# A change to a kernel

A Trainium2 kernel in Tile for eight cores. Each change is traced through the code before it is run; then its result is given, and at the end why.

## The inputs

From the reference program:

~~~python
kernel_name = 'mk_conv_attn_hybrid_d2_conv_nhwc768_r4_7e7bc7'
~~~

The reference program's inputs, by name, type and shape, before any split over the cores:

~~~text
x: bfloat16 [8, 32, 32, 192]
L0_conv_qkv_w: bfloat16 [192, 576]
L0_conv_qkv_b: bfloat16 [576]
L0_conv_proj_w: bfloat16 [192, 192]
L0_conv_proj_b: bfloat16 [192]
L0_conv_rel_pos_h: bfloat16 [63, 16]
L0_conv_rel_pos_w: bfloat16 [63, 16]
L1_attn_Wq: bfloat16 [192, 192]
L1_attn_bq: bfloat16 [192]
L1_attn_Wk: bfloat16 [192, 192]
L1_attn_bk: bfloat16 [192]
L1_attn_Wv: bfloat16 [192, 192]
L1_attn_bv: bfloat16 [192]
L1_ffn_W1: bfloat16 [16, 192, 192]
L1_ffn_b1: bfloat16 [16, 192]
L1_ffn_W2: bfloat16 [16, 192, 192]
L1_ffn_b2: bfloat16 [16, 192]
L1_ffn_Wg: bfloat16 [16, 192]
L1_ffn_bg: bfloat16 [16]
~~~

## The kernel

This version passes the check below. Parts that the changes do not touch are left out, as marked.

~~~python
import ml_dtypes
import numpy as np
from contextlib import ExitStack
import concourse.bass as bass
from concourse import mybir
from concourse.kernels.custom_comms.mesh import tile_mesh_allgather_device
BF = mybir.dt.bfloat16
F32 = mybir.dt.float32
U32 = mybir.dt.uint32
ACTF = mybir.ActivationFunctionType
OP = mybir.AluOpType
def input_shard_spec():
    return {"x": (("core_a", "core_b", "hbm"), None, None, None)}
def consts_np():
    c = {}
    c["ident"] = np.eye(128)
    oha = np.zeros((128, 8, 128))
    for kt in range(8):
        for q in range(128):
            m = (q % 4) * 4 + kt % 4
            for j in range(4):
                oha[32 * j + 16 + m, kt, q] = 1.0
    c["oha"] = oha.reshape(128, 1024)
    ohb = np.zeros((128, 128))
# ... lines 25 to 28 left out
    ea = np.zeros((63, 8, 4, 2, 16))
    for tt in range(8):
# ... lines 31 to 36 left out
    eb = np.zeros((63, 32, 32))
# ... lines 38 to 48 left out
GROUP = [list(range(8))]
PRIO = 120
def kernel(tc, ins, outs):
    nc = tc.nc
    V, S, G, T, SY = nc.vector, nc.scalar, nc.gpsimd, nc.tensor, nc.sync
# ... lines 54 to 56 left out
    with ExitStack() as es:
        cp = es.enter_context(tc.sbuf_pool(name="const", bufs=1))
        big = es.enter_context(tc.sbuf_pool(name="big", bufs=1))
        wk = es.enter_context(tc.sbuf_pool(name="work", bufs=2))
        pp = es.enter_context(tc.sbuf_pool(name="pp", bufs=5))
        scp = es.enter_context(tc.psum_pool(name="scp", bufs=1))
        up = es.enter_context(tc.psum_pool(name="up", bufs=1))
        mp = es.enter_context(tc.psum_pool(name="mp", bufs=1))
        dp = es.enter_context(tc.tile_pool(name="dp", bufs=1, space=bass.MemoryType.DRAM))
        def sb(name, shape, dt=BF, tag=None):
            return big.tile(shape, dt, name=name, tag=tag or name)
        def m32(name="m"):
            return mp.tile([128, 512], F32, tag="m", name=name)
        def m16(name="mb"):
            return mp.tile([128, 1024], BF, tag="m", name=name)
        xsb = sb("xsb", [128, 8, 192])
        xv = x[0].rearrange("h w c -> (h w) c").rearrange("(p t) c -> p t c", p=128)
        def const(name, shape):
            arr = cnp[name].astype(ml_dtypes.bfloat16)
            d = nc.inline_tensor(arr, name="c_" + name)
            t = cp.tile(shape, BF, name="k_" + name)
            return d, t
# ... lines 79 to 81 left out
        S.dma_start(out=xsb[:, 4:8, :], in_=xv[:, 4:8, :])
        relw = sb("relw", [63, 4, 32])
        relh = sb("relh", [63, 4, 32])
        V.memset(relw[:].rearrange("p a b -> p (a b)").bitcast(U32), 0)
        V.memset(relh[:].rearrange("p a b -> p (a b)").bitcast(U32), 0)
        S.dma_start(out=relw[:, :, 0:16], in_=ins["L0_conv_rel_pos_w"][:, :].unsqueeze(1).to_broadcast([63, 4, 16]))
        S.dma_start(out=relh[:, :, 0:16], in_=ins["L0_conv_rel_pos_h"][:, :].unsqueeze(1).to_broadcast([63, 4, 16]))
        eab = sb("eab", [63, 2048], tag="hx")
        ea, eb = eab[:, 0:1024], eab[:, 1024:2048]
# ... lines 91 to 98 left out
        gmA = cp.tile([128, 192], F32, name="gmA")
        gmB = cp.tile([64, 192], F32, name="gmB")
# ... lines 101 to 104 left out
        ohb_d, ohb = const("ohb", [128, 128])
        SY.dma_start(out=ohb[:], in_=ohb_d[:])
        eps5 = cp.tile([128, 1], F32, name="eps5")
        V.memset(eps5[:], 1e-5)
        wtmp = cp.tile([128, 1], F32, name="wtmp")
        S.preload_act_table_set("natural_log_exp_and_others")
        S.activation(wtmp[:], eps5[:], ACTF.Exp)
        ZZ = sb("ZZ", [128, 12288], tag="Z")
        ZA = ZZ[:, 0:8192].rearrange("p (a b c d e) -> p a b c d e", a=8, b=4, c=2, d=4)
        ZB = ZZ[:, 8192:12288].rearrange("p (a b c) -> p a b c", a=32, b=4)
        V.memset(ZZ[:, 8192:12288].bitcast(U32), 0)
        V.memset(ZZ[:, 0:4096].bitcast(U32), 0)
        def pad_alloc(name):
            pa = sb(name + "pA", [128, 3, 4, 32])
            pb = sb(name + "pB", [65, 3, 4, 32])
            G.memset(pa[:].rearrange("p g j c -> p (g j c)").bitcast(U32), 0)
            G.memset(pb[:].rearrange("p g j c -> p (g j c)").bitcast(U32), 0)
            return pa, pb
        def pad_fill(p, a, b, off):
            G.tensor_copy(p[0][:, :, :, 0:16], a[:, off:off + 192].rearrange("p (g j c) -> p g j c", g=3, j=4))
            G.tensor_copy(p[1][:, :, :, 0:16], b[:, off:off + 192].rearrange("p (g j c) -> p g j c", g=3, j=4))
# ... lines 126 to 128 left out
        mhalf = cp.tile([128, 8], F32, name="mhalf")
# ... lines 130 to 135 left out
        KV = sb("KV", [128, 6144], tag="X1")
        Va1 = KV[:, 0:3072].rearrange("p (a b c) -> p a b c", a=8, b=12)
        Ka = KV[:, 3072:6144].rearrange("p (a b) -> p a b", a=3)
        G.memset(Va1, 1.0)
        oTA = sb("oTA", [128, 512])
        oTB = sb("oTB", [65, 512])
        G.memset(oTB[64:65, :], 1.0)
        Va2 = sb("Va2", [128, 8, 12, 32])
        G.memset(Va2[:], 1.0)
        ones1 = cp.tile([1, 128], BF, name="ones1")
        G.memset(ones1[:], 1.0)
        px = scp.tile([128, 2048], F32, tag="sc4", name="px")
        xTA = px[:, 0:512].bitcast(BF)
        xTB = px[:, 512:1024].bitcast(BF)
        for tt in range(8):
            T.transpose(xTA[:, tt * 128:(tt + 1) * 128], xsb[:, tt, 0:128], ident[:])
        for tt in range(8):
            T.transpose(xTB[0:64, tt * 128:(tt + 1) * 128], xsb[:, tt, 128:192], ident[:])
        stA = wk.tile([128, 2, 6], F32, tag="gst", name="gstA")
        stB = wk.tile([128, 2, 6], F32, tag="gst", name="gstB")
        gs = wk.tile([128, 4], F32, tag="gs", name="gs")
        for h in range(2):
            V.bn_stats(stA[:, h, :], xTA[:, h * 512:h * 512 + 512])
        mvA = wk.tile([128, 2], F32, tag="gmv", name="mvA")
        V.bn_aggr(mvA[:], stA[:])
        junk = sb("junk", [64, 1024], tag="res")
        S.activation(junk[:], xTB[0:64, :], ACTF.Copy, accum_out=gs[0:64, 2:3])
        S.activation(junk[:], xTB[0:64, :], ACTF.Square, accum_out=gs[0:64, 3:4])
        V.tensor_copy(gs[:, 0:1], mvA[:, 0:1])
        V.scalar_tensor_tensor(gs[:, 1:2], mvA[:, 0:1], mvA[:, 0:1], mvA[:, 1:2], OP.mult, OP.add)
        V.tensor_scalar(gs[0:64, 2:4], gs[0:64, 2:4], 1.0 / 1024, None, OP.mult)
        gps = up.tile([128, 512], F32, tag="u", name="gps")
        T.matmul(gps[:, 0:2], lhsT=gmA[:, 0:128], rhs=gs[:, 0:2], start=True, stop=False)
        T.matmul(gps[:, 0:2], lhsT=gmB[:, 0:128], rhs=gs[0:64, 2:4], start=False, stop=True)
        T.matmul(gps[0:64, 4:6], lhsT=gmA[:, 128:192], rhs=gs[:, 0:2], start=True, stop=False)
        T.matmul(gps[0:64, 4:6], lhsT=gmB[:, 128:192], rhs=gs[0:64, 2:4], start=False, stop=True)
        def norm_coef(n, ps, nm):
            g = wk.tile([128, 2], F32, tag="ngg", name="ngg" + nm)
            V.tensor_copy(g[0:n, :], ps)
            var = wk.tile([128, 1], F32, tag="ngv", name="ngv" + nm)
            V.scalar_tensor_tensor(var[0:n, :], g[0:n, 0:1], g[0:n, 0:1], g[0:n, 1:2], OP.mult, OP.subtract)
            lv = wk.tile([128, 1], F32, tag="ngl", name="ngl" + nm)
            S.activation(lv[0:n, :], var[0:n, :], ACTF.Ln, scale=-1.0, bias=eps5[0:n, :])
            rs = wk.tile([128, 1], F32, tag="ngr", name="ngr" + nm)
            S.activation(rs[0:n, :], lv[0:n, :], ACTF.Exp, scale=-0.5)
            nb = wk.tile([128, 1], F32, tag="ngb", name="ngb" + nm)
            V.scalar_tensor_tensor(nb[0:n, :], g[0:n, 0:1], -1.0, rs[0:n, :], OP.mult, OP.mult)
            return rs, nb
        rsA, nbA = norm_coef(128, gps[:, 0:2], "A")
        rsB, nbB = norm_coef(64, gps[0:64, 4:6], "B")
        for h in range(2):
            c = slice(h * 512, h * 512 + 512)
            V.tensor_scalar(xnA[:, c], xTA[:, c], rsA[:], nbA[:], OP.mult, OP.add)
            S.activation(xnB[0:64, c], xTB[0:64, c], ACTF.Identity, scale=rsB[0:64, :], bias=nbB[0:64, :])
        def fill_rel():
            mz = px[:, 1024:2048]
            mh = scp.tile([128, 1024], F32, tag="sc2", name="mh")
            for h in range(2):
                T.matmul(mh[:, h * 512:h * 512 + 512], lhsT=relh[:].rearrange("p a b -> p (a b)"), rhs=eb[:, h * 512:h * 512 + 512], start=True, stop=True)
            for h in range(2):
                T.matmul(mz[:, h * 512:h * 512 + 512], lhsT=relw[:].rearrange("p a b -> p (a b)"), rhs=ea[:, h * 512:h * 512 + 512], start=True, stop=True)
            za = ZA.rearrange("p a b c d e -> p (a b c) d e")
            for j in range(4):
                r = slice(32 * j, 32 * j + 32)
                S.copy(ZB[r, :, j, :], mh[r, 0:1024].rearrange("p (a m) -> p a m", m=32))
            for h in range(2):
                for j in range(4):
                    r = slice(32 * j, 32 * j + 32)
                    eng = S.copy if (h == 0 and j % 2 == 0) else V.tensor_copy
                    eng(za[r, h * 32:h * 32 + 32, j, 16:32], mz[r, h * 512:h * 512 + 512].rearrange("p (a m) -> p a m", m=16))
        fill_rel()
        Qa = [[sb("Qa%d%d" % (a, b), [128, 3, 512], tag="Q%d%d" % (a, b)) for b in range(2)] for a in range(2)]
        RW = sb("RW", [128, 3, 1024])
        def proj_T(dst_ps, w, g, sA_, sB_, blk):
            c = slice(blk * 512, blk * 512 + 512)
            T.matmul(dst_ps, lhsT=w[0][:, g].rearrange("p j c -> p (j c)"), rhs=sA_[:, c], start=True, stop=False)
            T.matmul(dst_ps, lhsT=w[1][:, g].rearrange("p j c -> p (j c)"), rhs=sB_[:, c], start=False, stop=True)
        def k1(g, blk):
            ps = m32("k1ps")
            proj_T(ps[:], wk_, g, xnA, xnB, blk)
            c = slice(blk * 512, blk * 512 + 512)
            V.tensor_tensor(Ka[:, g, c], ps[:], oha[:, c], OP.add)
        def q1_parts(g, blk, first=False):
            st = {}
            c = slice(blk * 512, blk * 512 + 512)
            ev = S.copy if first else V.tensor_copy
            def p0():
                ps = m32("q1ps")
                proj_T(ps[:], wq, g, xnA, xnB, blk)
                st["q"] = wk.tile([128, 512], BF, tag="qT", name="qT")
                ev(st["q"][:], ps[:])
            def pa(a):
                qT = st["q"]
                ra = m32("ra")
                for tl in range(4):
                    for cc in range(4):
                        lw = ZA[:, blk * 4 + tl, cc, a].rearrange("p j m -> p (j m)")
                        rq = qT[:, tl * 128:(tl + 1) * 128].rearrange("p (h c) -> p c h", c=4)[:, cc, :]
                        ro = ra[:, tl * 128:(tl + 1) * 128].rearrange("p (h c) -> p c h", c=4)[:, cc, :]
                        T.matmul(ro, lhsT=lw, rhs=rq, start=True, stop=True)
                V.scalar_tensor_tensor(Qa[a][blk][:, g, :], qT[:], 0.25, ra[:], OP.mult, OP.add)
            def pb():
                qT = st["q"]
                rb = m32("rb")
                for qh in range(32):
                    rq = qT[:].rearrange("p (t q) -> p t q", t=4)[:, :, 4 * qh:4 * qh + 4]
                    ro = rb[:].rearrange("p (t q) -> p t q", t=4)[:, :, 4 * qh:4 * qh + 4]
                    T.matmul(ro, lhsT=ZB[:, qh].rearrange("p j m -> p (j m)"), rhs=rq, start=True, stop=True)
                ev(RW[:, g, c], rb[:])
            return [p0, pb, lambda: pa(0), lambda: pa(1)]
        def vproj(dst, sA_, sB_, wvA, wvB, t0):
            ps = m32("vps")
            for u in range(2):
                c = slice((t0 + u) * 128, (t0 + u) * 128 + 128)
                o = ps[:, u * 192:u * 192 + 192]
                T.matmul(o, lhsT=sA_[:, c], rhs=wvA, start=True, stop=False)
                T.matmul(o, lhsT=sB_[:, c], rhs=wvB, start=False, stop=True)
            V.tensor_copy(dst[:, t0:t0 + 2, :, 0:16], ps[:, 0:384].rearrange("p (t h c) -> p t h c", t=2, h=12))
        U_all = {}
        class Stream:
            def __init__(self, scores, scale, av):
                self.scores, self.scale, self.av = scores, scale, av
                self.cur = None
                self.size = 4
                self.hist = []
                self.ready = []
                self.hook = None
            def bank(self, u):
                if self.cur is None:
                    w = self.size
                    self.cur = scp.tile([128, w * 512], F32, tag="sc%d" % w, name="sct")
                    self.pt = pp.tile([128, w * 512], BF, tag="P%d" % w, name="P")
                    self.units = []
                b = len(self.units)
                self.units.append((u, self.cur[:, b * 512:b * 512 + 512], self.pt[:, b * 512:b * 512 + 512]))
                if len(self.units) == self.size:
                    self.flush()
            def flush(self):
                if self.cur is None:
                    return
                w = len(self.units) * 512
                with tc.high_priority(offset=PRIO):
                    self.scores(self.units)
                    S.activation(self.pt[:, 0:w], self.cur[:, 0:w], ACTF.Exp, scale=self.scale)
                self.hist.append(self.units)
                self.cur = None
                self.size = 6 - self.size
                self.emit_av(1)
                if self.hook:
                    self.hook()
            def emit_av(self, keep):
                while len(self.hist) > keep:
                    self.ready += self.hist.pop(0)
                while len(self.ready) >= 4 or (keep == 0 and self.ready):
                    self.av(self.ready[:4])
                    self.ready = self.ready[4:]
            def drain(self):
                self.flush()
                self.emit_av(0)
        class Background:
            def __init__(self):
                self.q = []
                self.credit = 0.0
                self.rate = 0.0
            def add(self, fns, n):
                self.q += list(fns)
                self.rate = len(self.q) / float(max(n, 1))
            def tick(self):
                self.credit += self.rate
                while self.q and self.credit >= 1.0:
                    self.q.pop(0)()
                    self.credit -= 1.0
                if not self.q:
                    self.credit = 0.0
            def flush(self):
                while self.q:
                    self.q.pop(0)()
        bgd = Background()
        rcall = sb("rcall", [128, 192], F32)
        def norm_o(g, n, U, O, rc):
            nt = n // 128
            ub = wk.tile([128, 512], BF, tag="ub", name="ub")
            V.tensor_copy(ub[:, 0:n], U[:, 0:n])
            tp = m16("utp")
            for tl in range(nt):
                T.transpose(tp[:, tl * 128:(tl + 1) * 128], ub[:, tl * 128:(tl + 1) * 128], ident[:])
            tv = tp[:, 0:n].rearrange("p (t j c) -> p t j c", t=nt, j=4)
            r4 = rc.rearrange("p (t j o) -> p t j o", t=nt, j=4)
            V.reciprocal(r4, tv[:, :, :, 16:17])
            V.tensor_tensor(O[:, 0:nt, g * 64:(g + 1) * 64].rearrange("p t (j c) -> p t j c", j=4),
                            tv[:, :, :, 0:16], r4.to_broadcast([128, nt, 4, 16]), OP.mult)
        def make_av(Va, blocks, Os, rc0):
            def av(units):
                for i in range(max(len(u[0][2]) for u in units)):
                    for (u, _, p) in units:
                        g, j, kts, blk = u
                        off, n = blocks[blk]
                        key = (blk, g)
                        if i >= len(kts):
                            continue
                        if key not in U_all:
                            U_all[key] = [up.tile([128, 512], F32, tag="u", name="U"), 0]
                        ent = U_all[key]
                        kt = kts[i]
                        T.matmul(ent[0][32 * j:32 * j + 32, 0:n], lhsT=Va[:, kt, 4 * g + j, :], rhs=p[:, i * n:(i + 1) * n],
                                 start=(kt == 0), stop=(kt == 7))
                        ent[1] += 1
                        if ent[1] == 32:
                            c = rc0 + (off // 128) * 12 + g * 4 * (n // 128)
                            norm_o(g, n, ent[0], Os[blk], rcall[:, c:c + 4 * (n // 128)])
                            del U_all[key]
            return av
        t1 = sb("t1", [128, 8, 192], F32)
        def layernorm(t, tts, dst):
            n = len(tts)
            mv = wk.tile([128, 4, 2], F32, tag="lmv", name="lmv")
            for i, tt in enumerate(tts):
                st = wk.tile([128, 6], F32, tag="lst", name="lst")
                V.bn_stats(st[:], t[:, tt, :])
                V.bn_aggr(mv[:, i, :], st[:])
            ve = wk.tile([128, 4], F32, tag="lve", name="lve")
            V.tensor_scalar(ve[:, 0:n], mv[:, 0:n, 1], 1e-5, None, OP.add)
            rs = wk.tile([128, 4], F32, tag="lrs", name="lrs")
            G.tensor_tensor(rs[:, 0:n], ve[:, 0:n], mhalf[:, 0:n], OP.pow)
            nb = wk.tile([128, 4], F32, tag="lnb", name="lnb")
            V.scalar_tensor_tensor(nb[:, 0:n], mv[:, 0:n, 0], -1.0, rs[:, 0:n], OP.mult, OP.mult)
            for i, tt in enumerate(tts):
                V.tensor_scalar(dst(i), t[:, tt, :], rs[:, i:i + 1], nb[:, i:i + 1], OP.mult, OP.add)
        def to_T(src, dA, dB, co):
            tp = m16("ttp")
            for tl in range(4):
                T.transpose(tp[:, tl * 128:(tl + 1) * 128], src(tl)[:, 0:128], ident[:])
            for tl in range(4):
                T.transpose(tp[0:64, 512 + tl * 128:512 + (tl + 1) * 128], src(tl)[:, 128:192], ident[:])
            c = slice(co, co + 512)
            V.tensor_copy(dA[:, c], tp[:, 0:512])
            V.tensor_copy(dB[0:64, c], tp[0:64, 512:1024])
        W = {}
        tn = {}
        def post1_parts(blk, O):
            st = {}
            def proj(tp):
                ps = m32("pjp")
                for u in range(2):
                    tl = tp * 2 + u
                    c = slice(tl * 128, tl * 128 + 128)
                    o = ps[:, u * 192:u * 192 + 192]
                    T.matmul(o, lhsT=oTA[:, c], rhs=W["pw"][0][:], start=True, stop=False)
                    T.matmul(o, lhsT=oTB[:, c], rhs=W["pw"][1][:], start=False, stop=True)
                t0 = blk * 4 + tp * 2
                V.tensor_tensor(t1[:, t0:t0 + 2, :].rearrange("p a b -> p (a b)"), ps[:, 0:384],
                                xsb[:, t0:t0 + 2, :].rearrange("p a b -> p (a b)"), OP.add)
            def ln():
                st["tn"] = wk.tile([128, 4, 192], BF, tag="tn", name="tn")
                layernorm(t1, [blk * 4 + i for i in range(4)], lambda i: st["tn"][:, i, :])
            def alloc():
                if blk == 0:
                    tn["A"] = sb("tnA", [128, 1024], tag="xnA")
                    tn["B"] = sb("tnB", [65, 1024], tag="xnB")
                    G.memset(tn["B"][64:65, :], 1.0)
                to_T(lambda tl: st["tn"][:, tl, :], tn["A"], tn["B"], blk * 512)
            return [lambda: to_T(lambda tl: O[:, tl, :], oTA, oTB, 0), lambda: proj(0), lambda: proj(1), ln, alloc]
        Q2, K2 = {}, {}
        def qk2_parts(blk):
            def al():
                Q2[blk] = sb("Q2_%d" % blk, [128, 3, 512], tag="Q0%d" % blk)
                K2[blk] = sb("K2_%d" % blk, [128, 3, 512], tag="Q1%d" % blk)
            def one(g, which):
                if not (blk in Q2):
                    al()
                w, d = (W["k2"], K2) if which == "k" else (W["q2"], Q2)
                ps = m32("qk2")
                proj_T(ps[:], w, g, tn["A"], tn["B"], blk)
                V.tensor_copy(d[blk][:, g, :], ps[:])
            r = []
            for g in range(3):
                r.append(lambda g=g: one(g, "k"))
                r.append(lambda g=g: one(g, "q"))
                if g == 0:
                    for tp in range(2):
                        r.append(lambda tp=tp: vproj(Va2, tn["A"], tn["B"], W["v2"][0][:], W["v2"][1][:], blk * 4 + tp * 2))
            return r
        blocks1 = {0: (0, 512), 1: (512, 512)}
        def scores1(units):
            for pas in range(2):
                for (u, o, _) in units:
                    g, j, kts, blk = u
                    kt = kts[0]
                    r = slice(32 * j, 32 * j + 32)
                    if pas == 0:
                        T.matmul(o, lhsT=Ka[r, g, kt * 128:kt * 128 + 128], rhs=Qa[kt // 4][blk][r, g, :], start=True, stop=False)
                    else:
                        T.matmul(o, lhsT=ohb[r, :], rhs=RW[r, g, blk * 512:blk * 512 + 512], start=False, stop=True)
        O1 = {b: wk.tile([128, 4, 192], BF, tag="O", name="O1_%d" % b) for b in range(2)}
        s1 = Stream(scores1, 1.0, make_av(Va1, blocks1, O1, 0))
        s1.hook = bgd.tick
        k1(0, 0)
        for f in q1_parts(0, 0, True):
            f()
        def wload(name, wap, bap):
            a = sb(name + "A", [128, 192])
            b = sb(name + "B", [65, 192])
            SY.dma_start(out=a[:], in_=wap[0:128, :])
            SY.dma_start(out=b[0:64, :], in_=wap[128:192, :])
            SY.dma_start(out=b[64:65, :], in_=bap[:].unsqueeze(0))
            return a, b
        def load_w(n):
            ab = sb(n + "s", [128, 24, 192], tag="X2")
            a, b = ab[:, 0:16, :], ab[:, 16:24, :]
            SY.dma_start(out=a, in_=ins[n][:, 0:128, :].rearrange("e h d -> h e d"))
            for hf in range(2):
                SY.dma_start(out=b[64 * hf:64 * hf + 64, :, :], in_=ins[n][8 * hf:8 * hf + 8, 128:192, :].rearrange("e h d -> h e d"))
            return a, b
        def loads2():
# ... lines 450 to 461 left out
            io_d = nc.inline_tensor(np.tile(np.arange(16, dtype=np.float32), (128, 1)), name="c_iota")
            W["iota"] = cp.tile([128, 16], F32, name="iota16")
# ... lines 464 to 470 left out
        W2p = sb("W2p", [128, 24, 192])
        def wt_parts(key, name, dst):
            def get():
                if key not in W:
                    W[key] = load_w(name)
                return W[key]
            def pA(i0):
                ps = m16("wtp")
                fa = get()[0].rearrange("p e d -> p (e d)")
                for u in range(4):
                    T.transpose(ps[:, u * 128:u * 128 + 128], fa[:, (i0 + u) * 128:(i0 + u + 1) * 128], ident[:])
                V.tensor_copy(dst[:, i0:i0 + 4, 0:128], ps[:, 0:512].rearrange("p (a b) -> p a b", a=4))
            def pB(i0):
                ps = m16("wtp")
                fb = get()[1].rearrange("p e d -> p (e d)")
                for u in range(4):
                    T.transpose(ps[:, u * 128:u * 128 + 128], fb[:, (i0 + u) * 128:(i0 + u + 1) * 128], ident[:])
                V.tensor_copy(dst[:].rearrange("p (hf i) c -> p i hf c", hf=2)[:, i0:i0 + 4, :, 128:192],
                              ps[:, 0:512].rearrange("p (i hf c) -> p i hf c", i=4, hf=2))
            return [lambda i0=i0: pA(i0) for i0 in range(0, 24, 4)] + [lambda i0=i0: pB(i0) for i0 in range(0, 12, 4)]
        wgA = sb("wgA", [128, 16])
        wgB = sb("wgB", [128, 16])
        def wg_trans():
            ps = m16("wgp")
            T.transpose(ps[:, 0:16], W["wg"][:, 0:128], ident[0:16, 0:16])
            T.transpose(ps[:, 16:32], W["wg"][:, 64:192], ident[0:16, 0:16])
            V.tensor_copy(wgA[:], ps[:, 0:16])
            V.tensor_copy(wgB[:], ps[:, 16:32])
        wvA, wvB = w1A[:, 384:576], w1B[:, 384:576]
        vp = [lambda t0=t0: vproj(Va1, xnA, xnB, wvA, wvB, t0) for t0 in (0, 2, 4, 6)]
        wt1 = wt_parts("1s", "L1_ffn_W1", W1p)
        wt2 = wt_parts("2s", "L1_ffn_W2", W2p)
        prep = {
            (0, 0): vp[0:1] + [lambda: k1(0, 1)] + vp[1:] + [lambda: k1(1, 0)] + q1_parts(1, 0) + [lambda: k1(1, 1)],
            (0, 1): [lambda: k1(2, 0)] + q1_parts(2, 0) + [lambda: k1(2, 1)],
            (0, 2): q1_parts(0, 1) + [wg_trans],
            (1, 0): q1_parts(1, 1) + q1_parts(2, 1),
            (1, 1): post1_parts(0, O1[0]),
            (1, 2): qk2_parts(0),
        }
        for blk in range(2):
            for g in range(3):
                bgd.add(prep[(blk, g)], 9)
                for kt in range(8):
                    for j in range(4):
                        s1.bank((g, j, [kt], blk))
        bgd.flush()
        s1.drain()
        for f in post1_parts(1, O1[1]) + qk2_parts(1):
            f()
        blocks2 = {0: (0, 256), 1: (256, 256), 2: (512, 256), 3: (768, 128), 4: (896, 128)}
        def scores2(units):
            for i in range(max(len(u[0][2]) for u in units)):
                for (u, o, _) in units:
                    g, j, kts, blk = u
                    off, n = blocks2[blk]
                    if i >= len(kts):
                        continue
                    kt = kts[i]
                    r = slice(32 * j, 32 * j + 32)
                    k4 = (kt % 4) * 128
                    T.matmul(o[:, i * n:(i + 1) * n], lhsT=K2[kt // 4][r, g, k4:k4 + 128],
                             rhs=Q2[off // 512][r, g, off % 512:off % 512 + n], start=True, stop=True)
        O2 = {b: sb("O2_%d" % b, [128, n // 128, 192]) for b, (_, n) in blocks2.items()}
        s2 = Stream(scores2, float(1.0 / np.sqrt(192.0)), make_av(Va2, blocks2, O2, 96))
        s2.hook = bgd.tick
        res = sb("res", [128, 8, 192], tag="res")
# ... lines 538 to 543 left out
        def ffn(b, last=False):
# ... lines 545 to 549 left out
            def trans3(src, ev):
                tp = m16("t3")
                for i in range(nt):
                    for s, c0 in enumerate((0, 128, 64)):
                        T.transpose(tp[:, s * n + i * 128:s * n + (i + 1) * 128], src(i)[:, c0:c0 + 128], ident[:])
                Sx = wk.tile([128, 3, 256], BF, tag="Sx", name="Sx")
                ev(Sx[:, :, 0:n], tp[:, 0:3 * n].rearrange("p (s t) -> p s t", s=3))
                return Sx
            def mask_mult(tg):
                Sx, M = st["S"], st["M"]
                mT = sb("mT", [128, 8, 3, 256], tag=tg)
                Mv = M[:, :, 0:n].rearrange("p (m two) t -> p m two t", two=2)
                def mul(eng, r, s, par):
                    k = r.stop - r.start
                    eng.tensor_tensor(mT[r, :, s, 0:n], Sx[r, s, 0:n].unsqueeze(1).to_broadcast([k, 8, n]), Mv[r, :, par, :], OP.mult)
                mul(G, slice(0, 64), 1, 0)
                mul(G, slice(64, 128), 1, 1)
                mul(V, slice(0, 128), 0, 0)
                mul(V, slice(0, 128), 2, 1)
                st["mT"] = mT
            def moe(i, Wp, bs):
                ps = m32("moe")
                mT = st["mT"]
                for k in range(24):
                    T.matmul(ps[:, 0:192], lhsT=mT[:, k // 3, k % 3, i * 128:(i + 1) * 128], rhs=Wp[:, k, :], start=(k == 0), stop=False)
                T.matmul(ps[:, 0:192], lhsT=st["maskT"][:, i * 128:(i + 1) * 128], rhs=bs[:], start=False, stop=True)
                return ps
            def load_M():
                M = wk.tile([128, 16, 256], BF, tag="M", name="M", bufs=2)
                d = st["md"]
                ts = d.tensor if hasattr(d, "tensor") else d
                SY.dma_start(out=M[:, :, 0:n], in_=bass.AP(ts, d.offset, [[0, 128], [n, 16], [1, n]]))
                st["M"] = M
            def a0():
                V.tensor_tensor(t1[:, t0:t0 + nt, :], t1[:, t0:t0 + nt, :], O2[b][:], OP.add)
                tx = wk.tile([128, 2, 256], BF, tag="tnx", name="tnx")
                layernorm(t1, tts, lambda i: tx[:, i, 0:192])
                V.tensor_copy(tx[:, 0:nt, 192:256], tx[:, 0:nt, 0:64])
                st["S"] = trans3(lambda i: tx[:, i, :], V.tensor_copy)
            def a1():
# ... lines 590 to 597 left out
                lg = wk.tile([128, 2, 16], F32, tag="lgs", name="lgs")
                V.tensor_copy(lg[:, 0:nt, :].rearrange("p a b -> p (a b)"), lp[:, 0:16 * nt])
                mk = wk.tile([128, 2, 16], BF, tag="mk", name="mk")
                for i in range(nt):
                    mx = wk.tile([128, 8], F32, tag="mx", name="mx")
                    ix = wk.tile([128, 8], U32, tag="ix", name="ix")
                    V.max_with_indices(mx[:], ix[:], lg[:, i, :])
                    xf = wk.tile([128, 1], F32, tag="xf", name="xf")
# ... lines 606 to 610 left out
                maskT = wk.tile([16, 256], BF, tag="maskT%d" % b, name="maskT", bufs=1)
                V.tensor_copy(maskT[:, 0:n], mtp[0:16, 0:n])
                st["maskT"] = maskT
                if last:
                    mb = scp.tile([128, 2048], F32, tag="sc4", name="mb")
                    for e in range(16):
                        T.matmul(mb[:, e * 128:(e + 1) * 128], lhsT=W["sel"][:, e, :], rhs=maskT[:, 0:128], start=True, stop=True)
                    M = wk.tile([128, 16, 256], BF, tag="M", name="M", bufs=2)
# ... lines 619 to 621 left out
                else:
                    d = dp.tile([16, n], BF, tag="md%d" % b, name="md%d" % b)
# ... lines 624 to 626 left out
            def a3(i):
                hp = moe(i, W1p, W["b1"])
                if last:
                    S.activation(hx[:, t0 + i, 0:192], hp[:, 0:192], ACTF.Gelu)
                else:
                    V.tensor_copy(hpre[:, t0 + i, :], hp[:, 0:192])
            def b0():
                G.tensor_copy(hx[:, t0:t0 + nt, 192:256], hx[:, t0:t0 + nt, 0:64])
                st["S"] = trans3(lambda i: hx[:, t0 + i, :], V.tensor_copy)
            def b2(i):
                yp = moe(i, W2p, W["b2"])
                V.tensor_tensor(res[:, t0 + i, :], yp[:, 0:192], t1[:, t0 + i, :], OP.add)
            A = [a0, a1]
            B = [lambda: mask_mult("X1")] + [lambda i=i: a3(i) for i in range(nt)]
            C = [b0, lambda: mask_mult("X2")] + [lambda i=i: b2(i) for i in range(nt)]
            return A, B, C, (load_M if not last else (lambda: None))
        def gelu(t0, t1_):
            S.activation(hx[:, t0:t1_, 0:192], hpre[:, t0:t1_, :], ACTF.Gelu)
        ov = out[:, :, :, :].rearrange("r h w c -> r (h w c)").rearrange("r (p f) -> p r f", p=128)
        def gather(t0, t1_):
            c = slice(t0 * 192, t1_ * 192)
            tile_mesh_allgather_device(tc, every[:, :, c], res[:, t0:t1_, :].rearrange("p t c -> p (t c)"), "R p f -> S p R f",
                                       replica_groups=GROUP)
            SY.dma_start(out=ov[:, :, c], in_=every[:, :, c])
        def merge(*ls):
            r = []
            n = max(len(l) for l in ls)
            for i in range(n):
                for l in ls:
                    if i < len(l):
                        r.append(l[i])
            return r
        def banks(blk, g, kts):
            off, n = blocks2[blk]
            m = 512 // n
            for k0 in range(0, len(kts), m):
                for j in range(4):
                    s2.bank((g, j, kts[k0:k0 + m], blk))
        lo, hi = [0, 1, 2, 3], [4, 5, 6, 7]
        nop = lambda: None
        F = {b: ffn(b, b == 4) for b in range(5)}
        bgd.add(wt1 + wt2, 16)
        banks(0, 0, lo)
        banks(0, 0, hi)
        banks(0, 1, lo + hi)
        banks(0, 2, lo + hi)
        bgd.add(F[0][0] + [nop] * 3 + F[0][1], 14)
        for g in range(3):
            banks(1, g, lo + hi)
        bgd.add(F[1][0] + [nop] * 3 + F[1][1] + [lambda: gelu(0, 4), F[0][3]], 10)
        for g in range(2):
            banks(2, g, lo + hi)
        bgd.add(F[0][2] + [F[1][3]] + F[1][2] + [lambda: gather(0, 4)], 6)
        banks(2, 2, lo + hi)
        bgd.add(F[2][0] + [nop] * 3 + F[2][1], 8)
        for g in range(3):
            banks(3, g, lo + hi)
        bgd.add(F[3][0] + [nop] * 3 + [lambda: gelu(4, 6), F[2][3]] + F[3][1] + F[2][2] + [lambda: gather(4, 6)], 8)
        for g in range(3):
            banks(4, g, lo + hi)
        s2.drain()
        bgd.flush()
        for f in F[4][0]:
            f()
        gelu(6, 7)
        F[3][3]()
        for f in F[4][1] + F[3][2] + F[4][2]:
            f()
        gather(6, 8)
~~~

## The check

Each version is built for the chip and then run in the instruction-level simulator with its race detector on. The run must end, and the outputs must be finite and agree with the reference within bounds. A version can fail by a data race, a semaphore race, a deadlock, NaN or inf, wrong values, a read of memory that it has not written, or a refusal by the build. The simulator fills memory that was never written with NaN and refuses most reads of bytes that still belong to an earlier tile. Tile gives a tile its slot at its first write; tiles of one tag take their slots in the order in which the code first writes them, while other ready work may be reordered; a deadlock over slots is found when the kernel is built.

## Change 1, to the kernel above

~~~diff
--- before.py
+++ after.py
@@ -158,12 +158,14 @@
             V.bn_stats(stA[:, h, :], xTA[:, h * 512:h * 512 + 512])
         mvA = wk.tile([128, 2], F32, tag="gmv", name="mvA")
         V.bn_aggr(mvA[:], stA[:])
-        junk = sb("junk", [64, 1024], tag="res")
-        S.activation(junk[:], xTB[0:64, :], ACTF.Copy, accum_out=gs[0:64, 2:3])
-        S.activation(junk[:], xTB[0:64, :], ACTF.Square, accum_out=gs[0:64, 3:4])
+        for h in range(2):
+            V.bn_stats(stB[0:64, h, :], xTB[0:64, h * 512:h * 512 + 512])
+        mvB = wk.tile([128, 2], F32, tag="gmv", name="mvB")
+        V.bn_aggr(mvB[0:64, :], stB[0:64])
+        V.tensor_copy(gs[0:64, 2:3], mvB[0:64, 0:1])
+        V.scalar_tensor_tensor(gs[0:64, 3:4], mvB[0:64, 0:1], mvB[0:64, 0:1], mvB[0:64, 1:2], OP.mult, OP.add)
         V.tensor_copy(gs[:, 0:1], mvA[:, 0:1])
         V.scalar_tensor_tensor(gs[:, 1:2], mvA[:, 0:1], mvA[:, 0:1], mvA[:, 1:2], OP.mult, OP.add)
-        V.tensor_scalar(gs[0:64, 2:4], gs[0:64, 2:4], 1.0 / 1024, None, OP.mult)
         gps = up.tile([128, 512], F32, tag="u", name="gps")
         T.matmul(gps[:, 0:2], lhsT=gmA[:, 0:128], rhs=gs[:, 0:2], start=True, stop=False)
         T.matmul(gps[:, 0:2], lhsT=gmB[:, 0:128], rhs=gs[0:64, 2:4], start=False, stop=True)
@@ -181,29 +183,32 @@
             nb = wk.tile([128, 1], F32, tag="ngb", name="ngb" + nm)
             V.scalar_tensor_tensor(nb[0:n, :], g[0:n, 0:1], -1.0, rs[0:n, :], OP.mult, OP.mult)
             return rs, nb
+        def fill_rel():
+            zc = sb("zc", [128, 2048], tag="X2")
+            mh = scp.tile([128, 1024], F32, tag="sc2", name="mh")
+            mz = px[:, 1024:2048]
+            for h in range(2):
+                T.matmul(mh[:, h * 512:h * 512 + 512], lhsT=relh[:].rearrange("p a b -> p (a b)"), rhs=eb[:, h * 512:h * 512 + 512], start=True, stop=True)
+            for h in range(2):
+                T.matmul(mz[:, h * 512:h * 512 + 512], lhsT=relw[:].rearrange("p a b -> p (a b)"), rhs=ea[:, h * 512:h * 512 + 512], start=True, stop=True)
+            S.copy(zc[:, 1024:2048], mh[:])
+            S.copy(zc[:, 0:1024], mz)
+            za = ZA.rearrange("p a b c d e -> p (a b c) d e")
+            for j in range(4):
+                r = slice(32 * j, 32 * j + 32)
+                eng = (S.copy if j % 2 else V.tensor_copy)
+                eng(ZB[r, :, j, :], zc[r, 1024:2048].rearrange("p (a m) -> p a m", m=32))
+            for j in range(4):
+                r = slice(32 * j, 32 * j + 32)
+                eng = (S.copy if j % 2 else V.tensor_copy)
+                eng(za[r, :, j, 16:32], zc[r, 0:1024].rearrange("p (a m) -> p a m", m=16))
+        fill_rel()
         rsA, nbA = norm_coef(128, gps[:, 0:2], "A")
         rsB, nbB = norm_coef(64, gps[0:64, 4:6], "B")
         for h in range(2):
             c = slice(h * 512, h * 512 + 512)
             V.tensor_scalar(xnA[:, c], xTA[:, c], rsA[:], nbA[:], OP.mult, OP.add)
             S.activation(xnB[0:64, c], xTB[0:64, c], ACTF.Identity, scale=rsB[0:64, :], bias=nbB[0:64, :])
-        def fill_rel():
-            mz = px[:, 1024:2048]
-            mh = scp.tile([128, 1024], F32, tag="sc2", name="mh")
-            for h in range(2):
-                T.matmul(mh[:, h * 512:h * 512 + 512], lhsT=relh[:].rearrange("p a b -> p (a b)"), rhs=eb[:, h * 512:h * 512 + 512], start=True, stop=True)
-            for h in range(2):
-                T.matmul(mz[:, h * 512:h * 512 + 512], lhsT=relw[:].rearrange("p a b -> p (a b)"), rhs=ea[:, h * 512:h * 512 + 512], start=True, stop=True)
-            za = ZA.rearrange("p a b c d e -> p (a b c) d e")
-            for j in range(4):
-                r = slice(32 * j, 32 * j + 32)
-                S.copy(ZB[r, :, j, :], mh[r, 0:1024].rearrange("p (a m) -> p a m", m=32))
-            for h in range(2):
-                for j in range(4):
-                    r = slice(32 * j, 32 * j + 32)
-                    eng = S.copy if (h == 0 and j % 2 == 0) else V.tensor_copy
-                    eng(za[r, h * 32:h * 32 + 32, j, 16:32], mz[r, h * 512:h * 512 + 512].rearrange("p (a m) -> p a m", m=16))
-        fill_rel()
         Qa = [[sb("Qa%d%d" % (a, b), [128, 3, 512], tag="Q%d%d" % (a, b)) for b in range(2)] for a in range(2)]
         RW = sb("RW", [128, 3, 1024])
         def proj_T(dst_ps, w, g, sA_, sB_, blk):
@@ -280,7 +285,7 @@
                 self.hist.append(self.units)
                 self.cur = None
                 self.size = 6 - self.size
-                self.emit_av(1)
+                self.emit_av(2)
                 if self.hook:
                     self.hook()
             def emit_av(self, keep):
@@ -334,16 +339,28 @@
                         if i >= len(kts):
                             continue
                         if key not in U_all:
-                            U_all[key] = [up.tile([128, 512], F32, tag="u", name="U"), 0]
+                            if n <= 256:
+                                if "U2" not in U_all:
+                                    U_all["U2"] = up.tile([128, 512], F32, tag="u", name="U2")
+                                    U_all["k"] = 0
+                                h = U_all["k"] % 2
+                                U_all["k"] += 1
+                                U_all[key] = [U_all["U2"][:, h * 256:h * 256 + 256], 0]
+                            else:
+                                U_all[key] = [up.tile([128, 512], F32, tag="u", name="U"), 0]
                         ent = U_all[key]
                         kt = kts[i]
                         T.matmul(ent[0][32 * j:32 * j + 32, 0:n], lhsT=Va[:, kt, 4 * g + j, :], rhs=p[:, i * n:(i + 1) * n],
-                                 start=(kt == 0), stop=(kt == 7))
+                                 start=(kt == 0 and not (Va is Va2 and key == (0, 1))), stop=(kt == 7 and not (Va is Va2 and key == (0, 0))))
                         ent[1] += 1
                         if ent[1] == 32:
-                            c = rc0 + (off // 128) * 12 + g * 4 * (n // 128)
-                            norm_o(g, n, ent[0], Os[blk], rcall[:, c:c + 4 * (n // 128)])
-                            del U_all[key]
+                            if Va is Va2 and key == (0, 0):
+                                continue
+                            for k2 in ([(0, 0), key] if Va is Va2 and key == (0, 1) else [key]):
+                                gg = k2[1]
+                                c = rc0 + (off // 128) * 12 + gg * 4 * (n // 128)
+                                norm_o(gg, n, U_all[k2][0], Os[blk], rcall[:, c:c + 4 * (n // 128)])
+                                del U_all[k2]
             return av
         t1 = sb("t1", [128, 8, 192], F32)
         def layernorm(t, tts, dst):
@@ -361,19 +378,23 @@
             V.scalar_tensor_tensor(nb[:, 0:n], mv[:, 0:n, 0], -1.0, rs[:, 0:n], OP.mult, OP.mult)
             for i, tt in enumerate(tts):
                 V.tensor_scalar(dst(i), t[:, tt, :], rs[:, i:i + 1], nb[:, i:i + 1], OP.mult, OP.add)
-        def to_T(src, dA, dB, co):
+        def to_T(src, dA, dB, co, nt):
             tp = m16("ttp")
-            for tl in range(4):
+            n = nt * 128
+            for tl in range(nt):
                 T.transpose(tp[:, tl * 128:(tl + 1) * 128], src(tl)[:, 0:128], ident[:])
-            for tl in range(4):
+            for tl in range(nt):
                 T.transpose(tp[0:64, 512 + tl * 128:512 + (tl + 1) * 128], src(tl)[:, 128:192], ident[:])
-            c = slice(co, co + 512)
-            V.tensor_copy(dA[:, c], tp[:, 0:512])
-            V.tensor_copy(dB[0:64, c], tp[0:64, 512:1024])
+            c = slice(co, co + n)
+            V.tensor_copy(dA[:, c], tp[:, 0:n])
+            V.tensor_copy(dB[0:64, c], tp[0:64, 512:512 + n])
         W = {}
         tn = {}
         def post1_parts(blk, O):
             st = {}
+            off, n = blocks1[blk]
+            nt = n // 128
+            t0 = off // 128
             def proj(tp):
                 ps = m32("pjp")
                 for u in range(2):
@@ -382,51 +403,60 @@
                     o = ps[:, u * 192:u * 192 + 192]
                     T.matmul(o, lhsT=oTA[:, c], rhs=W["pw"][0][:], start=True, stop=False)
                     T.matmul(o, lhsT=oTB[:, c], rhs=W["pw"][1][:], start=False, stop=True)
-                t0 = blk * 4 + tp * 2
-                V.tensor_tensor(t1[:, t0:t0 + 2, :].rearrange("p a b -> p (a b)"), ps[:, 0:384],
-                                xsb[:, t0:t0 + 2, :].rearrange("p a b -> p (a b)"), OP.add)
+                tt = t0 + tp * 2
+                V.tensor_tensor(t1[:, tt:tt + 2, :].rearrange("p a b -> p (a b)"), ps[:, 0:384],
+                                xsb[:, tt:tt + 2, :].rearrange("p a b -> p (a b)"), OP.add)
             def ln():
                 st["tn"] = wk.tile([128, 4, 192], BF, tag="tn", name="tn")
-                layernorm(t1, [blk * 4 + i for i in range(4)], lambda i: st["tn"][:, i, :])
-            def alloc():
+                layernorm(t1, [t0 + i for i in range(nt)], lambda i: st["tn"][:, i, :])
+            def fin():
                 if blk == 0:
                     tn["A"] = sb("tnA", [128, 1024], tag="xnA")
                     tn["B"] = sb("tnB", [65, 1024], tag="xnB")
                     G.memset(tn["B"][64:65, :], 1.0)
-                to_T(lambda tl: st["tn"][:, tl, :], tn["A"], tn["B"], blk * 512)
-            return [lambda: to_T(lambda tl: O[:, tl, :], oTA, oTB, 0), lambda: proj(0), lambda: proj(1), ln, alloc]
+                to_T(lambda tl: st["tn"][:, tl, :], tn["A"], tn["B"], off, nt)
+            return ([lambda: to_T(lambda tl: O[:, tl, :], oTA, oTB, 0, nt)] + [lambda tp=tp: proj(tp) for tp in range(nt // 2)]
+                    + [ln, fin])
         Q2, K2 = {}, {}
         def qk2_parts(blk):
-            def al():
-                Q2[blk] = sb("Q2_%d" % blk, [128, 3, 512], tag="Q0%d" % blk)
-                K2[blk] = sb("K2_%d" % blk, [128, 3, 512], tag="Q1%d" % blk)
+            off, n = blocks1[blk]
+            half = off // 512
             def one(g, which):
-                if not (blk in Q2):
-                    al()
+                if half not in Q2:
+                    Q2[half] = sb("Q2_%d" % half, [128, 3, 512], tag="Q0%d" % half)
+                    K2[half] = sb("K2_%d" % half, [128, 3, 512], tag="Q1%d" % half)
                 w, d = (W["k2"], K2) if which == "k" else (W["q2"], Q2)
                 ps = m32("qk2")
-                proj_T(ps[:], w, g, tn["A"], tn["B"], blk)
-                V.tensor_copy(d[blk][:, g, :], ps[:])
+                c = slice(off, off + n)
+                T.matmul(ps[:, 0:n], lhsT=w[0][:, g].rearrange("p j c -> p (j c)"), rhs=tn["A"][:, c], start=True, stop=False)
+                T.matmul(ps[:, 0:n], lhsT=w[1][:, g].rearrange("p j c -> p (j c)"), rhs=tn["B"][:, c], start=False, stop=True)
+                V.tensor_copy(d[half][:, g, off % 512:off % 512 + n], ps[:, 0:n])
             r = []
             for g in range(3):
                 r.append(lambda g=g: one(g, "k"))
                 r.append(lambda g=g: one(g, "q"))
                 if g == 0:
-                    for tp in range(2):
-                        r.append(lambda tp=tp: vproj(Va2, tn["A"], tn["B"], W["v2"][0][:], W["v2"][1][:], blk * 4 + tp * 2))
+                    for tp in range(n // 256):
+                        r.append(lambda tp=tp: vproj(Va2, tn["A"], tn["B"], W["v2"][0][:], W["v2"][1][:], off // 128 + tp * 2))
             return r
-        blocks1 = {0: (0, 512), 1: (512, 512)}
+        blocks1 = {0: (0, 512), 1: (512, 256), 2: (768, 256)}
         def scores1(units):
-            for pas in range(2):
-                for (u, o, _) in units:
-                    g, j, kts, blk = u
-                    kt = kts[0]
-                    r = slice(32 * j, 32 * j + 32)
-                    if pas == 0:
-                        T.matmul(o, lhsT=Ka[r, g, kt * 128:kt * 128 + 128], rhs=Qa[kt // 4][blk][r, g, :], start=True, stop=False)
-                    else:
-                        T.matmul(o, lhsT=ohb[r, :], rhs=RW[r, g, blk * 512:blk * 512 + 512], start=False, stop=True)
-        O1 = {b: wk.tile([128, 4, 192], BF, tag="O", name="O1_%d" % b) for b in range(2)}
+            for i in range(max(len(u[0][2]) for u in units)):
+                for pas in range(2):
+                    for (u, o, _) in units:
+                        g, j, kts, blk = u
+                        off, n = blocks1[blk]
+                        if i >= len(kts):
+                            continue
+                        kt = kts[i]
+                        r = slice(32 * j, 32 * j + 32)
+                        oo = o[:, i * n:(i + 1) * n]
+                        if pas == 0:
+                            T.matmul(oo, lhsT=Ka[r, g, kt * 128:kt * 128 + 128],
+                                     rhs=Qa[kt // 4][off // 512][r, g, off % 512:off % 512 + n], start=True, stop=False)
+                        else:
+                            T.matmul(oo, lhsT=ohb[r, :], rhs=RW[r, g, off:off + n], start=False, stop=True)
+        O1 = {b: sb("O1_%d" % b, [128, n // 128, 192]) for b, (_, n) in blocks1.items()}
         s1 = Stream(scores1, 1.0, make_av(Va1, blocks1, O1, 0))
         s1.hook = bgd.tick
         k1(0, 0)
@@ -503,20 +533,25 @@
         prep = {
             (0, 0): vp[0:1] + [lambda: k1(0, 1)] + vp[1:] + [lambda: k1(1, 0)] + q1_parts(1, 0) + [lambda: k1(1, 1)],
             (0, 1): [lambda: k1(2, 0)] + q1_parts(2, 0) + [lambda: k1(2, 1)],
-            (0, 2): q1_parts(0, 1) + [wg_trans],
-            (1, 0): q1_parts(1, 1) + q1_parts(2, 1),
+            (0, 2): q1_parts(0, 1) + q1_parts(1, 1),
+            (1, 0): q1_parts(2, 1),
             (1, 1): post1_parts(0, O1[0]),
             (1, 2): qk2_parts(0),
+            (2, 0): post1_parts(1, O1[1]),
+            (2, 1): qk2_parts(1),
+            (2, 2): [],
         }
-        for blk in range(2):
+        for blk in range(3):
+            n = blocks1[blk][1]
+            m = 512 // n
             for g in range(3):
-                bgd.add(prep[(blk, g)], 9)
-                for kt in range(8):
+                bgd.add(prep[(blk, g)], 9 if blk == 0 else 5)
+                for k0 in range(0, 8, m):
                     for j in range(4):
-                        s1.bank((g, j, [kt], blk))
+                        s1.bank((g, j, list(range(k0, k0 + m)), blk))
+        s1.drain()
         bgd.flush()
-        s1.drain()
-        for f in post1_parts(1, O1[1]) + qk2_parts(1):
+        for f in post1_parts(2, O1[2]) + qk2_parts(2) + [wg_trans]:
             f()
         blocks2 = {0: (0, 256), 1: (256, 256), 2: (512, 256), 3: (768, 128), 4: (896, 128)}
         def scores2(units):
@@ -562,8 +597,8 @@
                 def mul(eng, r, s, par):
                     k = r.stop - r.start
                     eng.tensor_tensor(mT[r, :, s, 0:n], Sx[r, s, 0:n].unsqueeze(1).to_broadcast([k, 8, n]), Mv[r, :, par, :], OP.mult)
-                mul(G, slice(0, 64), 1, 0)
-                mul(G, slice(64, 128), 1, 1)
+                mul(V, slice(0, 64), 1, 0)
+                mul(V, slice(64, 128), 1, 1)
                 mul(V, slice(0, 128), 0, 0)
                 mul(V, slice(0, 128), 2, 1)
                 st["mT"] = mT
@@ -666,9 +701,11 @@
         nop = lambda: None
         F = {b: ffn(b, b == 4) for b in range(5)}
         bgd.add(wt1 + wt2, 16)
+        lo, hi = [0, 1, 2, 3, 4, 5], [6, 7]
         banks(0, 0, lo)
+        banks(0, 1, lo)
         banks(0, 0, hi)
-        banks(0, 1, lo + hi)
+        banks(0, 1, hi)
         banks(0, 2, lo + hi)
         bgd.add(F[0][0] + [nop] * 3 + F[0][1], 14)
         for g in range(3):
~~~

### Trace

1. The diff, hunk by hunk.
 - Group-norm: `stB`, `mvB` (tag `gmv`) replace `junk`; `gs[0:64, 2:4]` comes from bn_stats.
 - `fill_rel` moves ahead of `norm_coef` and stages through `zc` (tag `X2`).
 - `emit_av(1)` becomes `emit_av(2)`.
 - `make_av`: a persistent `U2` bank (tag `u`) with two 256-column halves; changed start and stop flags and a delayed `norm_o` for stream 2 keys (0,0) and (0,1).
 - `to_T`, `post1_parts`, `qk2_parts`, `scores1`: three blocks of 512, 256, 256; `O1` moves to `big`.
 - `prep`: new schedule, divisor 5 for later blocks; drain precedes flush; `wg_trans` moves.
 - `mul`: two products move from G to V.
 - Stream 2: `lo` has 6 entries, `hi` 2; order (0,0)lo, (0,1)lo, (0,0)hi, (0,1)hi.

2. Group-norm. bn_stats reads `xTB[0:64, h*512:...]` in PSUM, one PSUM input, legal for VectorE. Two records of 512 feed `mvB`; mean and mean²+var land in columns 2 and 3, matching the removed sum/1024. Tags `gst` and `gmv` each hold two live tiles with bufs=2. Closed by the arithmetic.

3. `fill_rel`. `mh` is 2 banks of `sc2`; `mz` is banks 2 and 3 of `px`, while `xTA` and `xTB` occupy banks 0 and 1. `zc` is filled in both halves before the copies read it. 64×16 = 1024 matches `za[r, :, j, 16:32]`, and 32×32 matches `ZB[r, :, j, :]`. The printed later users of `X2` are first written after `zc` in code order. No fault here.

4. `U2`. Does a start in one half destroy the other half's sum? Stream 1 keys (1,0)...(2,2) take halves 0,1,0,1,0,1. Chunks of 4 units line up with whole j sets, so group (1,0) finishes before (1,1) starts. The Trainium skill's PSUM page says `first_mm` clears bits, not data, over bank × quadrant; finished data survives. In stream 2, `U_all["k"]` is 6, so (0,0) takes half 0 and (0,1) half 1, both open together. (0,1) has no start: the bits of its columns were cleared by (0,0)'s start at kt 0 in the same quadrant j, so its first matmul overwrites and later ones add. At 32 matmuls (0,0) does `continue`; at (0,1)'s 32 both are normalised with `gg` and `U_all[k2][0]`. Key (0,2) starts afterwards. The rule on open groups is met.

5. `scores1`. For i=0 and i=1 the two groups use columns 0:256 and 256:512 of one bank, and each closes before the next start. Same unit, same j, so the same row tile. `Qa[kt // 4][off // 512]` and `RW[r, g, off:off + n]` cover blocks 1 and 2 correctly.

6. Stream 1 schedule. Flushes alternate 4 and 2 units. Blocks 1 and 2 give 16 units per g. `q1_parts(0,1)+q1_parts(1,1)` are 8 items at rate 8/9 over 11 ticks in (0,2), so ready before (1,0). `q1_parts(2,1)` is emitted in (1,0) or early in (1,1), before (1,2). `post1_parts(1, O1[1])` enters in (2,0) at rate 4/5. Its first tick gives credit 0.8, no pop. At the second, flush 18 after the block-1 start, hist keeps 17 and 18, so 48 units are handed over and (1,2)'s `norm_o` precedes the pop. Closed, though only by the fractional credit.

7. Does `qk2_parts(1)` in (2,1) deadlock? `K2[1]` has tag `Q11`, the slot of `Qa[1][1]`, which the scores of (2,1) and (2,2) still read. The copy must wait for those scores while its `ps` holds the one `m` slot. Do the scores need `m`? They need `sc` and `P` slots; the AV matmuls need `U2`, whose earlier reader is the `ub` copy, with no `m` tile. `ub` has two slots, enough for (2,0) and (2,1) while their transposes wait. The scores of (2,2) can finish, `Qa[1][1]` is released, and the copy goes. It costs time; no cycle appears.

8. Stream 2 schedule under `emit_av(2)`. Blocks 0 and 1 are 48 units each, 16 flushes each. The first queue is 9+9 = 18 items at 18/16 = 1.125; 16 ticks pop all 18 and credit becomes 0. Then `F[0][0] + [nop]*3 + F[0][1]` is 2+3+3 = 8 items at 8/14. Tick 1 (flush 17) has 0.57, no pop. Tick 2 (flush 18) pops `a0`; hist keeps 17 and 18, flush 16 has been handed over, 48 units are done, and `norm_o` of (0,2) is already in the code. Block 0 is sound.

9. Block 1 in the same way. The 8 items are gone by tick 15 of its 16, and the empty queue sets credit to 0. Next comes `F[1][0] + [nop]*3 + F[1][1]` plus two, 2+3+3+2 = 10 items, with divisor 10: rate 1.0. At flush 33, the first of block 2, the order in `flush` is `self.emit_av(2)`, then `self.hook()`. hist holds 31, 32, 33 and only 31 is popped. Flush 31 ends with unit 93 and flush 32 carries units 94 and 95, counted from 0. `ready` handles whole fours: 92 units done, two left. Group (1,2) therefore has seen 12 of 16 units, and its `norm_o` has not been called.

10. The hook then adds 1.0 and pops `a0` of b=1: `V.tensor_tensor(t1[:, t0:t0 + nt, :], ..., O2[b][:], OP.add)`. `O2[1]` is `[128, 2, 192]`; columns 128:192 come only from `norm_o` with g=2, `O[:, 0:nt, g * 64:(g + 1) * 64]`. That call arises at flush 34, after `a0` in the code. Could the dependency tracker order it? It sees the read first and makes the write wait on it. With keep=1, flush 32 would have been handed over at flush 33, so the old code was in order. Does another line write those columns? `O2` tiles have their own tag `O2_1` and no memset is printed for them.

11. Consequence. The read bytes were never written, so the simulator's fill there is NaN. It enters `t1` for tokens 2 and 3, then layernorm: bn_stats over the row gives NaN statistics, and `res` adds `t1` directly. This is certain on every schedule, as it is fixed in code order.

12. The rest, briefly. `mul` on V uses SBUF operands at matching partitions. The `rcall` columns stay under 192: block 2 ends at 96, where stream 2 begins. `O1` needs 1536+768+768 = 3072 bytes, equal to the old two slots.

13. Weighing. The certain fault is `a0` of block 1 reading unwritten columns of `O2[1]`. It could be named as an unwritten read, but the stated simulator does not refuse that case; it supplies NaN, so the expected first sign is a NaN. The slot wait of step 7 is only a delay. The forecast is failure by NaN.

Verdict before the run: it produces NaN or inf (chance of passing: 5 in 100).

### Result

The version read memory that it had not written, or went out of bounds.

~~~text
concourse.bass_interp.WorkerFailure: Worker process crashed during simulation: 1 (exit code 1), 2 (exit code 1), 3 (exit code 1), 4 (exit code 1), 5 (exit code 1), 6 (exit code 1), 7 (exit code 1), 8 (exit code 1)
Worker 1 raised RuntimeError: Attempt to read data for sbuf tensor O2_1_2182 (id: 189) accessed memory that's partially uninitialized
(The other workers' errors are in this exception's `raised`, and on stderr.)
~~~

## Trying a fix

Steps 9 and 10 found this fault: the message's partially uninitialized `O2_1` is `O2[1]`, read by `a0` one flush early under `emit_av(2)`. The same slip stands at flushes 49 and 57 for `O2[2]` and `O2[3]`. Each `a0` needs one tick more.

~~~diff
--- before.py
+++ after.py
@@ -711,13 +711,13 @@
         for g in range(3):
             banks(1, g, lo + hi)
-        bgd.add(F[1][0] + [nop] * 3 + F[1][1] + [lambda: gelu(0, 4), F[0][3]], 10)
+        bgd.add([nop] + F[1][0] + [nop] * 2 + F[1][1] + [lambda: gelu(0, 4), F[0][3]], 10)
         for g in range(2):
             banks(2, g, lo + hi)
         bgd.add(F[0][2] + [F[1][3]] + F[1][2] + [lambda: gather(0, 4)], 6)
         banks(2, 2, lo + hi)
-        bgd.add(F[2][0] + [nop] * 3 + F[2][1], 8)
+        bgd.add([nop] + F[2][0] + [nop] * 2 + F[2][1], 8)
         for g in range(3):
             banks(3, g, lo + hi)
-        bgd.add(F[3][0] + [nop] * 3 + [lambda: gelu(4, 6), F[2][3]] + F[3][1] + F[2][2] + [lambda: gather(4, 6)], 8)
+        bgd.add([nop] + F[3][0] + [nop] * 2 + [lambda: gelu(4, 6), F[2][3]] + F[3][1] + F[2][2] + [lambda: gather(4, 6)], 8)
         for g in range(3):
             banks(4, g, lo + hi)
~~~

The leading `nop` takes the first tick at rates 1.0, 1.0 and 1.75, so `a0` comes at flushes 34, 50 and 58, after `emit_av(2)` has handed over the whole previous block. Queue lengths and rates stay the same, and later items keep their positions. The remaining risk is a second fault in the later stream-2 blocks, the gather or the final values, which the crash hid; the printed lines show none. Chance of passing: 87 in 100.

The patched version passed the check.

The pass confirms that the moved `nop` items close the unwritten read of `O2_1` and that the check finds no second fault behind it; the patched version was not run on a chip. It cures the fault and keeps `emit_av(2)`. Given up is one of the three `nop` items between `a1` and the next item in each of the three queues. The order still rests on tick counts. The hunks for `F[2]` and `F[3]` were not tested alone.

## Why change 1 failed

The deciding rule is in the message: a VectorE read of unwritten SBUF bytes is refused. `if self.hook: self.hook()` pops by tick credit alone and knows nothing of `norm_o`. In the kernel before the change `emit_av(1)` handed over flush 32 at flush 33, so `norm_o` preceded the hook. By the code, a chip would add whatever lay in those bytes to `t1`, likely giving wrong results (not run).

The trace in hindsight. The cause was right, the manner of failure was not. Steps 9 and 10 decided it, and their counts hold.

Step 11, "It enters `t1`", is false: the fill is NaN, as the check states, but the read itself is refused and no NaN gets further. Step 13, "the stated simulator does not refuse that case; it supplies NaN", is false for the same reason.

Step 12 went on without testing blocks 2 and 3, which by the code have the same exposure. The build completed, so the slot doubt of step 7 produced no build deadlock. The patched version leaves `U2` and `zc` as they were, and its pass agrees with steps 3 and 4.

To carry over. When a change delays producers in a software pipeline, as `emit_av(1)` to `emit_av(2)` does, count at every block boundary whether a consumer released by tick credit is emitted before the last write; rates of 1 or more pop the first queued item at the first tick.
